# A change to a kernel

A Trainium2 kernel in raw Bass. Each change is traced through the code before it is run; then its result is given, and at the end why.

## The inputs

From the reference program:

~~~python
kernel_name = 'mk_decoder_postln_d1_seqx_r4_7557f7'
~~~

The reference program's inputs, by name, type and shape:

~~~text
x: float32 [16, 128, 1024]
ctx_4096: float32 [16, 128, 1024]
L0_attn_w_q: float32 [1024, 1024]
L0_attn_w_k: float32 [1024, 1024]
L0_attn_w_v: float32 [1024, 1024]
L0_attn_w_out: float32 [1024, 1024]
L0_xattn_weight: float32 [128, 128, 3]
L0_ffn_w_gate: float32 [2752, 1024]
L0_ffn_w_up: float32 [2752, 1024]
L0_ffn_w_down: float32 [1024, 2752]
~~~

## The kernel

This version passes the check below. Parts that the changes do not touch are left out, as marked.

~~~python
from contextlib import ExitStack
import numpy as np
import concourse.bass as bass
from concourse import mybir
P = 128
B, S, D = 16, 128, 1024
H, HD = 16, 64
KT = D // P
I = 2752
IT = -(-I // P)
HALF = 512
WCH = 16
# ... lines 13 to 16 left out
MAGIC = 12582912.0
FIT = 2.0 ** 14
FOLD = 2.0 ** -21
GROW = 2.0 ** 10
EPS_LN, EPS_Q, EPS_COS = 1e-5, 1e-5, 1e-8
# ... lines 22 to 25 left out
F16 = mybir.dt.float16
# ... lines 27 to 29 left out
AX_X = mybir.AxisListType.X
# ... lines 31 to 37 stand in the diff
class Steps:
    def __init__(self, eng, sem):
        self.eng, self.sem, self.start, self.turn, self.n = eng, sem, 0, 0, 0
    def done(self, ins):
        ins.then_inc(self.sem, 1)
        self.n += 1
        return self.n
    def wait(self, n):
        self.eng.wait_ge(self.sem, self.start + self.turn + n)
    def loop(self, turn, per):
        self.start, self.turn, self.n, self.per = self.start + self.n, turn * per, 0, per
    def end_loop(self, turns, name):
        if self.n != self.per:
            raise ValueError(f"{name}: {self.n} steps in a turn, {self.per} said")
# ... lines 52 to 58 stand in the diff
    tern_dram = nc.dram_tensor("ternary_scratch", (3 * WCH, P, CW), U8, kind="Internal").ap()
    with ExitStack() as stack:
        def sb(name, shape, dt):
            return stack.enter_context(nc.sbuf_tensor(name, shape, dt))
        def sem(name):
            return stack.enter_context(nc.semaphore(name))
        ps = stack.enter_context(nc.psum_tensor("ps", [P, 8, HALF], F32))
        idf = sb("idf", [P, P], F32)
        idb = sb("idb", [P, P], BF16)
        expo = sb("expo", [P, 2, 9], F32)
        wsc = sb("wsc", [P, 3], F32)
        magic = sb("magic", [P, 1], F32)
        weights = sb("weights", [P, 4 * KT + 2, D], F32)
# ... lines 72 to 77 left out
        gate8 = w8[:, 0:KT * I].rearrange("p (k n) -> p k n", k=KT)
        up8 = w8[:, KT * I:2 * KT * I].rearrange("p (k n) -> p k n", k=KT)
        down8 = w8[:, 2 * KT * I:2 * KT * I + IT * D].rearrange("p (k n) -> p k n", k=IT)
        over_qkv = [(2 * KT * I + IT * D) // 4]
        over_out = [3 * KT * D]
# ... lines 83 to 101 stand in the diff
        wboth = sb("wboth", [P, 2], F32)
# ... lines 103 to 118 left out
        prob = sb("prob", [P, 2, 4, P], F32)
        probT = sb("probT", [P, 2, 4, P], F32)
# ... lines 121 to 138 left out
        sims = [wch[:, 0, 0:D], wch[:, 1, 0:D], x_in[:]]
# ... lines 140 to 154 stand in the diff
        w_norm = sem("w_norm")
# ... lines 156 to 197 left out
        ffn_in = sem("ffn_in")
# ... lines 199 to 205 stand in the diff
        conv_max = sem("conv_max")
        conv_max_all = sem("conv_max_all")
        convw_ready = sem("convw_ready")
        weighed = sem("weighed")
        conv_high = sem("conv_high")
        conv_ready = sem("conv_ready")
        acc_full = sem("acc_full")
        acc_free = sem("acc_free")
        silu_ready = sem("silu_ready")
        hs_ready = sem("hs_ready")
        h_rounded = sem("h_rounded")
        hq_ready = sem("hq_ready")
        trh_full = [sem("trh_full0"), sem("trh_full1")]
# ... lines 219 to 228 stand in the diff
            return b * (SUMS // 2) + c // 2 if mode == "sum" else b * (CUTS // 2) + (PASS * (SUMS - CUTS) // 2 + c // 2)
# ... lines 230 to 235 left out
        PJ, TR, SC, OB = 0, 2, 4, 6
        TH, AC = 4, 6
# ... lines 238 to 252 left out
        def _(sp):
# ... lines 254 to 266 left out
            sp.dma_start(sim_dram[:, 0, 0:1], zrow[0:B], allow_slow_non_contiguous=True).then_inc(sims_stored, 16)
            def load_sims(n):
# ... lines 269 to 278 stand in the diff
                    idx = b * SUMS + c if mode == "sum" else (b - PASS) * CUTS + c
                    sp.dma_start(wch[:, c % 2], w_ffn[bass.ds(idx, 1)].rearrange("o p n -> p (o n)")) \
# ... lines 281 to 304 left out
                if not has_next:
# ... lines 306 to 309 left out
                    src = tern_dram[2 * WCH:3 * WCH].rearrange("r p n -> (r p n)").rearrange("(i n) -> i n", n=D)
                    full = (IT - 1) * P
                    src_t = src[0:full].rearrange("(k p) n -> p k n", p=P)
                    for lo, hi in ((0, 7), (7, 14), (14, IT - 1)):
                        sp.dma_start(down8[:, lo:hi].bitcast(U8), src_t[:, lo:hi]).then_inc(ffn_in, 16)
                    sp.dma_start(down8[0:I - full, IT - 1].bitcast(U8), src[full:I]).then_inc(ffn_in, 16)
                if has_next and not has_next2:
# ... lines 317 to 323 stand in the diff
                    load_sims(0)
# ... lines 325 to 332 left out
                if first:
                    sp.wait_ge(w_split, 4 * KT)
# ... lines 335 to 343 stand in the diff
                    dst = sim_dram[bass.ds(b, 1), row, off:off + D].rearrange("o (p t) -> p (o t)", t=8)
                    sp.dma_start(dst, cosines[:, j]).then_inc(sims_stored, 16)
                sp.wait_ge(x1_ready, b + 1)
                sp.dma_start(x1_dram[bass.ds(b, 1)].rearrange("o s d -> s (o d)"), xres).then_inc(x1_stored, 16)
# ... lines 348 to 366 stand in the diff
            def transposes(pair, tiles, first_wait=None):
                for w in range(2):
                    pe.wait_ge(tr_free[w], pair)
                    for t in range(4):
                        ins = nc.tensor.transpose(ps[:, TR + w, t * P:(t + 1) * P], tiles[4 * w + t], idf[:])
# ... lines 372 to 384 left out
            def conv(n, uses):
                if not (isinstance(uses, int) and uses == 0):
                    pe.wait_ge(pair_free[0], uses)
                for kk in range(3):
                    pe.wait_ge(conv_ready, n * 3 + (kk + 1))
                    for a, w in ((0, 0), (0, 1), (1, 0)):
                        for c in range(2):
                            ins = nc.tensor.matmul(ps[:, c], convw_parts[:, w, kk], conv_parts[:, kk, a, c * HALF:(c + 1) * HALF],
                                                   start=(kk == 0 and a + w == 0), stop=(kk == 2 and a == 1))
                ins.then_inc(pair_full[0], 1)
# ... lines 395 to 405 stand in the diff
# ... lines 406 to 415 left out
            def turn(b, mode, has_next, has_next2):
# ... lines 417 to 470 left out
                for c in range(2):
                    pe.wait_ge(pj_free[c], pj_out(b))
                    product(PJ + c, oT, w_parts[:, 3], c).then_inc(pj_full[c], 1)
                    if c == 0 and not has_next:
                        xq_T(0, 0)
            pe.wait_ge(const_in, 64)
# ... lines 477 to 526 stand in the diff
                act.wait_ge(tr_full[w], pair + 1)
                nc.scalar.copy(dst, ps[:, TR + w].rearrange("p (t n) -> p t n", t=4)).then_inc(tr_free[w], 1)
            def high_x(n):
                act.wait_ge(x_scale, n + 1)
                if not (isinstance(n, int) and n == 0):
                    act.wait_ge(pj_full[1], 3 if isinstance(n, int) and n == 1 else pj_uses(n - 1, 5) + 1)
                nc.scalar.mul(xT[:, 0].rearrange("p t n -> p (t n)"), x_in[:], xfit[:, 4:5]).then_inc(parts_high, 1)
            def v_chunk(n, c):
# ... lines 535 to 543 stand in the diff
                act.wait_ge(w_scale, m + 1)
# ... lines 545 to 555 stand in the diff
# ... lines 556 to 606 left out
                for w in range(2):
                    copy_bank(w, tr_pair(b, 3), probT[:, w])
                abs_chunk(4)
# ... lines 610 to 616 stand in the diff
                    high_x(b + 2)
                if has_next:
# ... lines 619 to 633 left out
            for n in range(4 * KT):
# ... lines 635 to 638 left out
                if n == 3 * KT + 1:
                    high_x(1)
# ... lines 641 to 664 stand in the diff
            def rope(n, j):
                dve.wait_ge(pj_full[j % 2], pj_uses(n, j) + 1)
                dve.wait_ge(roped, n * 4 + j)
                src = ps[:, PJ + j % 2]
# ... lines 669 to 706 left out
            def thresholds():
# ... lines 708 to 713 left out
                for a, half in enumerate((0.5, -0.5)):
                    s = st.done(nc.vector.tensor_scalar(thr_all[:, :, a].rearrange("p (m c) -> p m c", m=3),
                                                        wsc[:].unsqueeze(2).broadcast_to([P, 3, WCH]), half, None, ALU.mult))
                st.wait(s)
            def scale_steps(src, scale):
# ... lines 719 to 735 stand in the diff
                st.wait(st.done(power(cfit[:, 2:3], cfit[:, 1:2])))
                st.wait(st.done(nc.vector.reciprocal(cfit[:, 3:4], cfit[:, 2:3])))
                st.done(nc.vector.tensor_scalar(cfit[:, 4:5], cfit[:, 2:3], 1.0 / FIT / GROW, None, ALU.mult))
                st.wait(st.done(nc.vector.tensor_scalar(cfit[:, 3:4], cfit[:, 3:4], FIT, None, ALU.mult)))
                high, low = (convw_parts[:, a].rearrange("p k n -> p (k n)") for a in range(2))
# ... lines 741 to 777 stand in the diff
# ... lines 778 to 786 left out
            def turn(b, mode, has_next, has_next2):
# ... lines 788 to 855 left out
# ... lines 856 to 862 stand in the diff
                if has_next2:
                    x_maximum(b + 2)
# ... lines 865 to 871 stand in the diff
                    integers_x(0)
# ... lines 873 to 881 left out
# ... lines 882 to 888 stand in the diff
                                                   op0=ALU.mult, op1=ALU.add).then_inc(pj_free[c], 1)
# ... lines 890 to 893 left out
# ... lines 894 to 902 stand in the diff
# ... lines 903 to 960 left out
            st.wait(st.done(nc.vector.tensor_tensor(wboth[:, 1:2], wnorm[:, 2, 3:4], wnorm[:, 3, 3:4], ALU.mult)))
            x_undo(1)
            st.done(nc.vector.scalar_tensor_tensor(out=undo[:, 0, 0:1], in0=xfit[:, 7:8], scalar=xfit[:, 7:8],
# ... lines 964 to 1025 stand in the diff
            def rope_add(n, j):
# ... lines 1027 to 1039 left out
            def w_all(m):
                pool.wait_ge(w_norm, m + 1)
                st.wait(st.done(nc.gpsimd.partition_all_reduce(wnorm[:, m, 1:2], wnorm[:, m, 0:1], P, RADD)))
# ... lines 1043 to 1055 stand in the diff
                    rope_add(b + 1, 1)
                pool.wait_ge(ctx_loaded, b * 32 + 32)
# ... lines 1058 to 1064 stand in the diff
                    x_all(b + 2)
                if has_next:
# ... lines 1067 to 1081 left out
                if has_next and not has_next2:
                    pool.wait_ge(sims_ready, b + 1)
# ... lines 1084 to 1092 stand in the diff
                nc.gpsimd.tensor_tensor(rstd[:, 1:2], rstd[:, 0:1], expo[:, 0, 0:1], ALU.pow).then_inc(rstd_ready, 1)
# ... lines 1094 to 1107 left out
# ... lines 1108 to 1120 stand in the diff
    from concourse.bass_utils import run_bass_kernel_spmd
# ... lines 1122 to 1124 left out
    row = np.arange(P)
# ... lines 1126 to 1146 left out
~~~

## The check

Each version is built for the chip and then run in the instruction-level simulator with its race detector on. The run must end, and the outputs must be finite and agree with the reference within bounds. A version can fail by a data race, a semaphore race, a deadlock, NaN or inf, wrong values, a read of memory that it has not written, or a refusal by the build. The simulator fills memory that was never written with NaN and refuses most reads of bytes that still belong to an earlier tile. The race detector takes semaphore waits and drains, with what follows from them, as order. Queue order serves between TensorE's matmuls and transposes, except in the row-tile case below; on another engine it does not order a compute instruction's write after an earlier compute instruction's read, whatever the distance. It also counts as data races, when nothing orders them, two engines on one PSUM bank and 32-partition quadrant, reads included; two matmuls from different row tiles of one tiling mode into one bank and quadrant; and two Pool instructions in which different Q7 cores both read or both write the same 16 partitions, the cores being counted from each operand's start partition. A wait on an engine's compute instruction covers its earlier compute instructions. Most reads of SBUF or PSUM bytes last written under another tensor's name are refused, padding included.

## Change 1, to the kernel above

~~~diff
--- before.py
+++ after.py
@@ -31,7 +31,7 @@
 RADD = bass.bass_isa.ReduceOp.add
 RMAX = bass.bass_isa.ReduceOp.max
 CHUNKS = [(c * HALF, min(HALF, I - c * HALF)) for c in range(-(-I // HALF))]
-HT_USES = ((0, 6), (6, 12), (12, 17), (17, 22))
+HT_USES = ((0, 8), (8, 16), (16, 22))
 HQ_NEEDS = [-(-min(hi * P, I) * 4 // I) for _, hi in HT_USES]
 def apart(eng):
     eng.nop(nofuse=True)
@@ -52,7 +52,7 @@
         self.start, self.turn, self.n = self.start + turns * self.per, 0, 0
 DVE_TURN = {"sum": 19, "cut": 31}
 POOL_TURN = {"sum": 5, "cut": 5}
-DVE_TURN2 = 19
+DVE_ITER = 19
 def decoder(nc, x, xT_in, ctx, wqT, wkT, wvT, woT, w_ffn, conv_w, cos, sin, causal, ident, out):
     x1_dram = nc.dram_tensor("x1_scratch", (B, S, D), F32, kind="Internal").ap()
     sim_dram = nc.dram_tensor("sim_scratch", (B, 3, PITCH), F32, kind="Internal").ap()
@@ -83,19 +83,16 @@
         def over(area, words):
             area[0] += words
             return weights[:].rearrange("p j n -> p (j n)")[:, area[0] - words:area[0]]
-        convG = over(over_qkv, 4 * D).rearrange("p (j n) -> p j n", j=4)
-        conv_parts = convG[:, 0:3].rearrange("p j n -> p (j n)").bitcast(F16).rearrange("p (k a n) -> p k a n", k=3, a=2)
-        x1p = over(over_qkv, D + 2)
-        x2n = over(over_qkv, D)
-        xqT = over(over_qkv, D // 2).bitcast(BF16).rearrange("p (t n) -> p t n", n=P)
-        convw_parts = over(over_qkv, 3 * P).bitcast(F16).rearrange("p (a k n) -> p a k n", a=2, k=3)
-        hbuf = over(over_out, I)
+        convG = over(over_qkv, 3 * D).rearrange("p (j n) -> p j n", j=3)
+        conv_parts = over(over_qkv, 3 * D).bitcast(F16).rearrange("p (k a n) -> p k a n", k=3, a=2)
+        x1p_even = over(over_qkv, D + 2)
+        xqT_even = over(over_qkv, D // 2).bitcast(BF16).rearrange("p (t n) -> p t n", n=P)
+        hbufs = [over(over_out, I), over(over_out, I)]
         hq = over(over_out, IT * P // 2).bitcast(BF16)
-        hT = over(over_out, IT * P // 2).bitcast(BF16).rearrange("p (t n) -> p t n", n=P)
         silu = over(over_out, 2 * HALF).rearrange("p (a n) -> p a n", a=2)
         if over_qkv[0] > 3 * KT * D or over_out[0] > 4 * KT * D:
             raise ValueError("phase 2 buffers do not fit over the weights")
-        def hquarter(a, buf=hbuf):
+        def hquarter(a, buf):
             return buf[:, a * (I // 4):(a + 1) * (I // 4)]
         wsq = sb("wsq", [P, 4, KT], F32)
         wnorm = sb("wnorm", [P, 4, 4], F32)
@@ -140,15 +137,27 @@
         convw = rope_s[:, 0:3 * P]
         xq = rope_c[:].bitcast(BF16)
         xrnd = xT[:].rearrange("p a t n -> p (a t n)").bitcast(F32)
-        x2c, y = q, k
+        x2s, y = [q[:], k[:]], v
+        convw_parts = sb("convw_parts", [P, 2, 3, P], F16)
+        x1_odd = sb("x1_odd", [P, D + 2], F32)
+        xqT_odd = sb("xqT_odd", [P, KT, P], BF16)
+        xqTs = [xqT_even, xqT_odd[:]]
+        x1ps = [x1p_even, x1_odd[:]]
+        hT_low = probT[:].rearrange("p a t n -> p (a t n)").bitcast(BF16).rearrange("p (t n) -> p t n", n=P)
+        hT_top = prob[:].rearrange("p a t n -> p (a t n)").bitcast(BF16).rearrange("p (t n) -> p t n", n=P)
+        def hT(lo, hi):
+            return hT_low[:, lo:hi] if hi <= 16 else hT_top[:, lo - 16:hi - 16]
         cfit = sb("cfit", [P, 5], F32)
         hmax = sb("hmax", [P, 8], F32)
         amax = sb("amax", [P, 2], F32)
-        xscale = sb("xscale", [P, 4], F32)
+        xscale = sb("xscale", [P, 2, 4], F32)
         hscale = sb("hscale", [P, 4], F32)
         stats2 = sb("stats2", [P, 2, 6], F32)
         mv2 = sb("mv2", [P, 2], F32)
         rstd2 = sb("rstd2", [P, 2], F32)
+        stats3 = sb("stats3", [P, 2, 6], F32)
+        mv3 = sb("mv3", [P, 2], F32)
+        rstd3 = sb("rstd3", [P, 2], F32)
         const_in = sem("const_in")
         w_in = [[sem(f"w{m}_in{h}") for h in range(KT // 2)] for m in "qkvo"]
         w_squared = sem("w_squared")
@@ -199,7 +208,7 @@
         convw_in = sem("convw_in")
         set_up2 = sem("set_up2")
         padded = sem("padded")
-        x1_loaded = sem("x1_loaded")
+        x1_loaded = [sem("x1_loaded0"), sem("x1_loaded1")]
         sims_loaded = [sem(f"sims_loaded{kk}") for kk in range(3)]
         pair_full = [sem("pair_full0"), sem("pair_full1")]
         pair_free = [sem("pair_free0"), sem("pair_free1")]
@@ -219,10 +228,11 @@
         trh_free = [sem("trh_free0"), sem("trh_free1")]
         var2_ready = sem("var2_ready")
         rstd2_ready = sem("rstd2_ready")
+        var3_ready = sem("var3_ready")
+        rstd3_ready = sem("rstd3_ready")
         xs_ready = sem("xs_ready")
         x_rounded = sem("x_rounded")
         xq_ready = sem("xq_ready")
-        x2_copied = sem("x2_copied")
         out_ready = sem("out_ready")
         out_stored = sem("out_stored")
         def wch_uses(b, mode, c):
@@ -269,10 +279,12 @@
                 for kk in range(3):
                     for row in range(3):
                         lo, hi = (-(-max(P * r - kk, 0) // 3) for r in (row, row + 1))
-                        sp.dma_start(sims[kk][lo:hi], sim_dram[bass.ds(n, 1), row, 0:D].broadcast_to([hi - lo, D])) \
-                            .then_inc(sims_loaded[kk], 16)
-            def load_x1(n):
-                sp.dma_start(x1p[:, 1:D + 1], x1_dram[bass.ds(n, 1)].rearrange("o s d -> s (o d)")).then_inc(x1_loaded, 16)
+                        for at, to in ((lo, lo + 32), (lo + 32, hi)):
+                            sp.dma_start(sims[kk][at:to], sim_dram[bass.ds(n, 1), row, 0:D].broadcast_to([to - at, D])) \
+                                .then_inc(sims_loaded[kk], 16)
+            def load_x1(n, par):
+                sp.dma_start(x1ps[par][:, 1:D + 1], x1_dram[bass.ds(n, 1)].rearrange("o s d -> s (o d)")) \
+                    .then_inc(x1_loaded[par], 16)
             def turn(b, mode, has_next, has_next2):
                 def w_load(c):
                     sp.wait_ge(wch_free[c % 2], wch_uses(b, mode, c))
@@ -317,7 +329,7 @@
                     for w in range(2):
                         sp.wait_ge(pj_full[w], pj_uses(B - 1, 5) + 1)
                         sp.wait_ge(tern_stored[w], 16 * 3 * WCH // 2)
-                    load_x1(0)
+                    load_x1(0, 0)
                     sp.wait_ge(roped, 4 * B)
                     sp.dma_start(convw, conv_w).then_inc(convw_in, 16)
                     sp.wait_ge(parts_ready, B)
@@ -335,9 +347,8 @@
                     residual_load()
                 if not has_next:
                     sp.wait_ge(weighed, 3)
+                    load_x1(1, 1)
                     load_sims(1)
-                    sp.wait_ge(pair_free[0], 1)
-                    load_x1(1)
                 sp.wait_ge(sims_ready, b + 1)
                 for j, row in ((0, 1), (1, 2), (1, 0)):
                     off = 1 if row == 0 else 0
@@ -348,19 +359,29 @@
             turns(sp, turn)
             sp.wait_ge(x1_stored, 16 * B)
             sp.wait_ge(sims_stored, 16 * (3 * B + 1))
-            def turn2(i, load):
+            sp.wait_ge(pair_free[0], 1)
+            load_x1(2, 0)
+            sp.wait_ge(weighed, 6)
+            load_sims(2)
+            def store_out(n):
+                sp.wait_ge(out_ready, n + 1)
+                sp.dma_start(out[bass.ds(n, 1)].rearrange("o s d -> s (o d)"), y[:]).then_inc(out_stored, 16)
+            def turn2(i, par, first=False, load=True):
                 if load:
-                    sp.wait_ge(weighed, i * 3 + 6)
-                    load_sims(i + 2)
-                    sp.wait_ge(pair_free[0], i * 4 + 5)
-                    load_x1(i + 2)
-                sp.wait_ge(out_ready, i + 1)
-                sp.dma_start(out[bass.ds(i, 1)].rearrange("o s d -> s (o d)"), y[:]).then_inc(out_stored, 16)
-            turn2(0, True)
-            with sp.Fori(1, B - 2) as i:
-                turn2(i, True)
-            turn2(B - 2, False)
-            turn2(B - 1, False)
+                    sp.wait_ge(pair_free[0], i * 4 + 3)
+                    load_x1(i + 3, 1 - par)
+                if not first:
+                    store_out(i - 1)
+                if load:
+                    sp.wait_ge(weighed, i * 3 + 9)
+                    load_sims(i + 3)
+            turn2(0, 0, first=True)
+            with sp.Fori(0, 6) as j:
+                turn2(j * 2 + 1, 1)
+                turn2(j * 2 + 2, 0)
+            for i in range(B - 3, B):
+                turn2(i, i % 2, load=False)
+            store_out(B - 1)
             sp.wait_ge(out_stored, 16 * B)
         @block.tensor
         def _(pe):
@@ -395,11 +416,11 @@
             def xq_T(n, uses):
                 pe.wait_ge(xq_ready, n + 1)
                 if not (isinstance(uses, int) and uses == 0):
-                    pe.wait_ge(pair_free[1], uses)
-                bank = ps[:, 2].bitcast(BF16)
+                    pe.wait_ge(trh_free[0], uses)
+                bank = ps[:, TH].bitcast(BF16)
                 for t in range(KT):
                     ins = nc.tensor.transpose(bank[:, t * P:(t + 1) * P], xq[:, t * P:(t + 1) * P], idb[:])
-                ins.then_inc(pair_full[1], 1)
+                ins.then_inc(trh_full[0], 1)
             def first_qkv(m):
                 pe.wait_ge(parts_ready, 1)
                 for half in range(2):
@@ -477,50 +498,65 @@
             for m in range(3):
                 first_qkv(m)
             turns(pe, turn)
-            def turn2(i, has_next):
-                pe.wait_ge(pair_free[1], i * 4 + 1)
-                for c, (at, n) in enumerate(CHUNKS):
-                    w = c % 2
-                    pe.wait_ge(pair_free[w], i * 4 + (1 + c // 2))
-                    apart(pe)
-                    for a, w8m in enumerate((gate8, up8)):
-                        for t in range(KT):
-                            ins = nc.tensor.matmul(ps[:, 2 * w + a, 0:n], xqT[:, t], w8m[:, t, at:at + n],
-                                                   start=(t == 0), stop=(t == KT - 1))
-                    ins.then_inc(pair_full[w], 1)
-                if has_next:
-                    conv(i + 1, i * 4 + 4)
-                if isinstance(i, int) and i == 0:
+            def chunk(c, w, uses, par):
+                at, n = CHUNKS[c]
+                if not (isinstance(uses, int) and uses == 0):
+                    pe.wait_ge(pair_free[w], uses)
+                apart(pe)
+                for a, w8m in enumerate((gate8, up8)):
+                    for t in range(KT):
+                        ins = nc.tensor.matmul(ps[:, 2 * w + a, 0:n], xqTs[par][:, t], w8m[:, t, at:at + n],
+                                               start=(t == 0), stop=(t == KT - 1))
+                ins.then_inc(pair_full[w], 1)
+            def turn2(i, par, has_next=True):
+                more = 1 if has_next else 0
+                if has_next:
+                    conv(i + 1, i * 4 + 2)
+                chunk(2, 1, i * 3 + 1, par)
+                chunk(3, 0, i * 4 + (2 + more), par)
+                chunk(4, 1, i * 3 + 2, par)
+                if has_next:
+                    xq_T(i + 1, i * 2 + 1)
+                chunk(5, 0, i * 4 + (3 + more), par)
+                if has_next:
+                    pe.wait_ge(trh_free[0], i * 2 + 2)
+                    chunk(0, 1, i * 3 + 3, 1 - par)
+                    chunk(1, 0, i * 4 + 5, 1 - par)
+                first = isinstance(i, int) and i == 0
+                if first:
                     pe.wait_ge(padded, 1)
+                h_uses = (i * 2, i * 2 + (1 + more), i * 2 + 1)
                 for u, (lo, hi) in enumerate(HT_USES):
-                    w = u % 2
-                    if not (isinstance(i, int) and i == 0 and u < 2):
-                        pe.wait_ge(trh_free[w], i * 2 + u // 2)
+                    w = 1 - u % 2
+                    if not (first and u == 0):
+                        pe.wait_ge(trh_free[w], h_uses[u])
                     pe.wait_ge(hq_ready, i * 4 + HQ_NEEDS[u])
                     bank = ps[:, TH + w].bitcast(BF16)
                     for t in range(lo, hi):
                         ins = nc.tensor.transpose(bank[:, (t - lo) * P:(t - lo + 1) * P], hq[:, t * P:(t + 1) * P], idb[:])
                     ins.then_inc(trh_full[w], 1)
-                if not (isinstance(i, int) and i == 0):
+                if not first:
                     pe.wait_ge(acc_free, i)
-                for t in range(IT):
-                    if t in (0, 12):
-                        for w in range(2):
-                            pe.wait_ge(trh_free[w], i * 2 + (1 if t == 0 else 2))
-                        apart(pe)
-                    if t == 19 and has_next:
-                        xq_T(i + 1, i * 4 + 4)
-                    for c in range(2):
-                        ins = nc.tensor.matmul(ps[:, AC + c], hT[:, t], down8[:, t, c * HALF:(c + 1) * HALF],
-                                               start=(t == 0), stop=(t == IT - 1))
+                for u, (lo, hi) in enumerate(HT_USES):
+                    pe.wait_ge(trh_free[1 - u % 2], h_uses[u] + 1)
+                    apart(pe)
+                    tiles = hT(lo, hi)
+                    for t in range(lo, hi):
+                        for c in range(2):
+                            ins = nc.tensor.matmul(ps[:, AC + c], tiles[:, t - lo], down8[:, t, c * HALF:(c + 1) * HALF],
+                                                   start=(t == 0), stop=(t == IT - 1))
                 ins.then_inc(acc_full, 1)
+            pe.wait_ge(ffn_in, 16 * 8)
+            pe.wait_ge(trh_free[0], 1)
+            chunk(0, 1, 0, 0)
             for c in range(2):
                 pe.wait_ge(pj_free[c], pj_out(B - 1) + 1)
-            pe.wait_ge(ffn_in, 16 * 8)
-            turn2(0, True)
-            with pe.Fori(1, B - 1) as i:
-                turn2(i, True)
-            turn2(B - 1, False)
+            chunk(1, 0, 1, 0)
+            turn2(0, 0)
+            with pe.Fori(0, 7) as j:
+                turn2(j * 2 + 1, 1)
+                turn2(j * 2 + 2, 0)
+            turn2(B - 1, 1, has_next=False)
         @block.scalar
         def _(act):
             def copy_bank(w, pair, dst):
@@ -535,9 +571,9 @@
                 act.wait_ge(pj_full[c], pj_uses(n, 4 + c) + 1)
                 act.wait_ge(pv_full, n * 2)
                 nc.scalar.mul(v[:, c * HALF:(c + 1) * HALF], ps[:, PJ + c], FOLD).then_inc(pj_free[c], 1)
-            def round_x(n):
+            def round_x(n, par):
                 act.wait_ge(xs_ready, n + 1)
-                nc.scalar.activation(xrnd, x2n, ACT.Identity, scale=xscale[:, 0:1], bias=magic[:, 0:1]) \
+                nc.scalar.activation(xrnd, x2s[par], ACT.Identity, scale=xscale[:, par, 0:1], bias=magic[:, 0:1]) \
                     .then_inc(x_rounded, 1)
             def high_w(n):
                 m, t = n // KT, n % KT
@@ -545,11 +581,11 @@
                 if n >= 2:
                     act.wait_ge(w_split, n - 1)
                 nc.scalar.mul(w_parts[:, m, t, 0], weights[:, n + 2], wnorm[:, m, 2:3]).then_inc(w_high, 1)
-            def conv_high_part(n, kk):
+            def conv_high_part(n, kk, conv_uses=None):
+                if conv_uses is not None:
+                    act.wait_ge(pair_full[0], conv_uses)
                 act.wait_ge(weighed, n * 3 + (kk + 1))
-                if not (isinstance(n, int) and n == 0 and kk == 0):
-                    act.wait_ge(conv_ready, n * 3 + kk)
-                nc.scalar.copy(conv_parts[:, kk, 0], convG[:, kk + 1]).then_inc(conv_high, 1)
+                nc.scalar.mul(conv_parts[:, kk, 0], convG[:, kk], GROW).then_inc(conv_high, 1)
             def turn(b, mode, has_next, has_next2):
                 def high_wo(t):
                     if isinstance(b, int) and b == 0:
@@ -610,7 +646,9 @@
                 abs_chunk(5)
                 oT_high_part(1)
                 if last:
-                    round_x(0)
+                    round_x(0, 0)
+                    for kk in range(3):
+                        conv_high_part(1, kk, 1)
                 if has_next:
                     v_chunk(b + 1, 0)
                 if has_next2:
@@ -641,24 +679,41 @@
                     v_chunk(0, 0)
                     v_chunk(0, 1)
             turns(act, turn)
-            def turn2(i, has_next):
-                for c, (at, n) in enumerate(CHUNKS):
-                    w = c % 2
-                    act.wait_ge(pair_full[w], i * 4 + (2 + c // 2))
-                    nc.scalar.activation(silu[:, w, 0:n], ps[:, 2 * w, 0:n], ACT.Silu, scale=xscale[:, 1:2]) \
-                        .then_inc(silu_ready, 1)
-                    if has_next and 1 <= c <= 3:
-                        conv_high_part(i + 1, c - 1)
+            def gate(c, w, uses, par):
+                n = CHUNKS[c][1]
+                act.wait_ge(pair_full[w], uses + 1)
+                nc.scalar.activation(silu[:, w, 0:n], ps[:, 2 * w, 0:n], ACT.Silu, scale=xscale[:, par, 1:2]) \
+                    .then_inc(silu_ready, 1)
+            def turn2(i, par, has_next=True, has_next2=True):
+                more = 1 if has_next else 0
+                gate(2, 1, i * 3 + 1, par)
+                if has_next:
+                    round_x(i + 1, 1 - par)
+                gate(3, 0, i * 4 + (2 + more), par)
+                if has_next2:
+                    conv_high_part(i + 2, 0, i * 4 + 3)
+                gate(4, 1, i * 3 + 2, par)
+                gate(5, 0, i * 4 + (3 + more), par)
                 act.wait_ge(hs_ready, i + 1)
                 for a in (0, 2):
-                    nc.scalar.activation(hquarter(a), hquarter(a), ACT.Identity,
+                    nc.scalar.activation(hquarter(a, hbufs[par]), hquarter(a, hbufs[par]), ACT.Identity,
                                          scale=hscale[:, 0:1], bias=magic[:, 0:1]).then_inc(h_rounded, 1)
                 if has_next:
-                    round_x(i + 1)
-            turn2(0, True)
-            with act.Fori(1, B - 1) as i:
-                turn2(i, True)
-            turn2(B - 1, False)
+                    gate(0, 1, i * 3 + 3, 1 - par)
+                if has_next2:
+                    conv_high_part(i + 2, 1, i * 4 + 3)
+                if has_next:
+                    gate(1, 0, i * 4 + 5, 1 - par)
+                if has_next2:
+                    conv_high_part(i + 2, 2, i * 4 + 3)
+            gate(0, 1, 0, 0)
+            gate(1, 0, 1, 0)
+            turn2(0, 0)
+            with act.Fori(0, 6) as j:
+                turn2(j * 2 + 1, 1)
+                turn2(j * 2 + 2, 0)
+            for i in range(B - 3, B):
+                turn2(i, i % 2, i < B - 1, i < B - 2)
         @block.vector
         def _(dve):
             st = Steps(dve, dve_steps)
@@ -719,17 +774,14 @@
                 st.wait(st.done(nc.vector.tensor_reduce(amax[:, 0:1], src, AX_X, ALU.max, apply_absolute_value=True)))
                 st.wait(st.done(nc.vector.tensor_scalar(amax[:, 1:2], amax[:, 0:1], EPS_Q, 1.0 / 127.0, ALU.max, ALU.mult)))
                 return nc.vector.reciprocal(scale, amax[:, 1:2])
-            def norm_sums(buf):
+            def norm_sums(buf, stats_, mv_, rstd_, var_ready_):
                 for c in range(2):
-                    s = st.done(nc.vector.bn_stats(stats2[:, c], buf[:, c * HALF:(c + 1) * HALF]))
+                    s = st.done(nc.vector.bn_stats(stats_[:, c], buf[:, c * HALF:(c + 1) * HALF]))
                 st.wait(s)
                 apart(dve)
-                s = st.done(nc.vector.bn_aggr(mv2[:], stats2[:].rearrange("p a b -> p (a b)")))
-                st.wait(s)
-                nc.vector.tensor_scalar(rstd2[:, 0:1], mv2[:, 1:2], EPS_LN, None, ALU.add).then_inc(var2_ready, 1)
-            def norm_out(buf, n):
-                dve.wait_ge(rstd2_ready, n)
-                return nc.vector.tensor_scalar(buf, buf, mv2[:, 0:1], rstd2[:, 1:2], ALU.subtract, ALU.mult)
+                s = st.done(nc.vector.bn_aggr(mv_[:], stats_[:].rearrange("p a b -> p (a b)")))
+                st.wait(s)
+                nc.vector.tensor_scalar(rstd_[:, 0:1], mv_[:, 1:2], EPS_LN, None, ALU.add).then_inc(var_ready_, 1)
             def convw_factors():
                 dve.wait_ge(conv_max_all, 1)
                 st.wait(st.done(nc.vector.tensor_scalar(cfit[:, 1:2], cfit[:, 1:2], 1e-30, None, ALU.max)))
@@ -741,37 +793,34 @@
                 st.wait(st.done(nc.vector.tensor_scalar(high, convw, cfit[:, 3:4], None, ALU.mult)))
                 nc.vector.scalar_tensor_tensor(out=low, in0=convw, scalar=cfit[:, 3:4], in1=high, op0=ALU.mult,
                                                op1=ALU.subtract).then_inc(convw_ready, 1)
-            def weigh(n, kk):
+            def first_weigh(kk):
                 if kk == 0:
-                    dve.wait_ge(x1_loaded, n * 16 + 16)
-                    if not (isinstance(n, int) and n == 0):
-                        dve.wait_ge(conv_ready, n * 3)
-                dve.wait_ge(sims_loaded[kk], n * 48 + 48)
-                nc.vector.scalar_tensor_tensor(out=convG[:, kk + 1], in0=x1p[:, kk:kk + D], scalar=GROW, in1=sims[kk],
-                                               op0=ALU.mult, op1=ALU.mult).then_inc(weighed, 1)
+                    dve.wait_ge(x1_loaded[0], 16)
+                dve.wait_ge(sims_loaded[kk], 96)
+                nc.vector.tensor_tensor(convG[:, kk], x1ps[0][:, kk:kk + D], sims[kk], ALU.mult).then_inc(weighed, 1)
             def conv_low_part(n, kk):
                 dve.wait_ge(conv_high, n * 3 + (kk + 1))
-                nc.vector.tensor_tensor(conv_parts[:, kk, 1], convG[:, kk + 1], conv_parts[:, kk, 0], ALU.subtract) \
-                    .then_inc(conv_ready, 1)
-            def residual(n, uses):
+                nc.vector.scalar_tensor_tensor(out=conv_parts[:, kk, 1], in0=convG[:, kk], scalar=GROW, in1=conv_parts[:, kk, 0],
+                                               op0=ALU.mult, op1=ALU.subtract).then_inc(conv_ready, 1)
+            def residual(par, uses):
                 dve.wait_ge(pair_full[0], uses + 1)
-                if not (isinstance(n, int) and n == 0):
-                    dve.wait_ge(x2_copied, n)
-                nc.vector.scalar_tensor_tensor(out=x2n, in0=ps[:, 0:2].rearrange("p a n -> p (a n)"), scalar=cfit[:, 4:5],
-                                               in1=x1p[:, 1:D + 1], op0=ALU.mult, op1=ALU.add) \
+                nc.vector.scalar_tensor_tensor(out=x2s[par], in0=ps[:, 0:2].rearrange("p a n -> p (a n)"), scalar=cfit[:, 4:5],
+                                               in1=x1ps[par][:, 1:D + 1], op0=ALU.mult, op1=ALU.add) \
                     .then_inc(pair_free[0], 1)
                 dve.wait_ge(pair_free[0], uses + 1)
-            def scale_x(norms):
-                st.wait(st.done(norm_out(x2n, norms)))
-                scale_steps(x2n, xscale[:, 0:1])
-                nc.vector.tensor_scalar(xscale[:, 1:3], wsc[:, 0:2], amax[:, 1:2], None, ALU.mult).then_inc(xs_ready, 1)
+                norm_sums(x2s[par], stats2, mv2, rstd2, var2_ready)
+            def scale_x(n, par):
+                dve.wait_ge(rstd2_ready, n + 1)
+                st.wait(st.done(nc.vector.tensor_scalar(x2s[par], x2s[par], mv2[:, 0:1], rstd2[:, 1:2], ALU.subtract, ALU.mult)))
+                scale_steps(x2s[par], xscale[:, par, 0:1])
+                nc.vector.tensor_scalar(xscale[:, par, 1:3], wsc[:, 0:2], amax[:, 1:2], None, ALU.mult).then_inc(xs_ready, 1)
             def integers_x(n):
                 dve.wait_ge(x_rounded, n + 1)
                 nc.vector.tensor_scalar(xq, xrnd, MAGIC, 127.0, ALU.subtract, ALU.min).then_inc(xq_ready, 1)
-            def xqT_out(uses):
-                dve.wait_ge(pair_full[1], uses + 1)
-                nc.vector.tensor_scalar(xqT, ps[:, 2].bitcast(BF16).rearrange("p (t n) -> p t n", n=P), -128.0, None,
-                                        ALU.max).then_inc(pair_free[1], 1)
+            def xqT_out(par, uses):
+                dve.wait_ge(trh_full[0], uses + 1)
+                nc.vector.tensor_scalar(xqTs[par], ps[:, TH].bitcast(BF16).rearrange("p (t n) -> p t n", n=P), -128.0, None,
+                                        ALU.max).then_inc(trh_free[0], 1)
             def split_w(m, tiles):
                 for t in tiles:
                     n = KT * m + t
@@ -856,7 +905,6 @@
                 oT_low_part(0)
                 if last:
                     residual(0, 0)
-                    norm_sums(x2n)
                 cut_chunk(1)
                 if has_next:
                     rope(b + 1, 3)
@@ -865,7 +913,7 @@
                 cut_chunk(2)
                 if last:
                     oT_low_part(1)
-                    scale_x(1)
+                    scale_x(0, 0)
                 dve.wait_ge(ctx_mult, b + 1)
                 nc.vector.reduce_sum(dot[:], sq[:, 0:8], AX_X).then_inc(dots_ready, 1)
                 if last:
@@ -882,7 +930,7 @@
                 dve.wait_ge(xres_loaded, b * 16 + 16)
                 for c in range(2):
                     if c == 1 and not has_next:
-                        xqT_out(0)
+                        xqT_out(0, 0)
                     dve.wait_ge(pj_full[c], pj_out(b) + 1)
                     half = xres[:, c * HALF:(c + 1) * HALF]
                     nc.vector.scalar_tensor_tensor(out=half, in0=ps[:, PJ + c], scalar=undo[:, 0, 1:2], in1=half,
@@ -894,9 +942,9 @@
                     if c == 0 and has_next and not has_next2:
                         dve.wait_ge(convw_in, 16)
                         nc.vector.tensor_reduce(cfit[:, 0:1], convw, AX_X, ALU.max, apply_absolute_value=True).then_inc(conv_max, 1)
-                        dve.wait_ge(set_up2, 2)
+                        dve.wait_ge(set_up2, 4)
                         for kk in range(3):
-                            weigh(0, kk)
+                            first_weigh(kk)
                 if has_next:
                     st.wait(st.done(nc.vector.tensor_copy(undo[:, 0], undo[:, 1])))
                 if has_next2:
@@ -964,62 +1012,82 @@
                                                    in1=wboth[:, 0:1], op0=ALU.mult, op1=ALU.mult))
             st.wait(st.done(nc.vector.tensor_tensor(undo[:, 0, 1:2], xfit[:, 7:8], wboth[:, 1:2], ALU.mult)))
             turns(dve, turn, st, thresholds, DVE_TURN)
-            def turn2(i, has_next):
-                def h_max(c):
-                    at, n = CHUNKS[c]
-                    dve.wait_ge(pair_free[c % 2], i * 4 + (2 + c // 2))
-                    return st.done(nc.vector.tensor_reduce(hmax[:, c:c + 1], hbuf[:, at:at + n], AX_X, ALU.max,
-                                                           apply_absolute_value=True))
-                for c, (at, n) in enumerate(CHUNKS):
-                    w = c % 2
-                    dve.wait_ge(silu_ready, i * len(CHUNKS) + (c + 1))
-                    nc.vector.scalar_tensor_tensor(out=hbuf[:, at:at + n], in0=ps[:, 2 * w + 1, 0:n], scalar=xscale[:, 2:3],
-                                                   in1=silu[:, w, 0:n], op0=ALU.mult, op1=ALU.mult).then_inc(pair_free[w], 1)
-                    if has_next and 1 <= c <= 3:
-                        conv_low_part(i + 1, c - 1)
-                    if has_next and c <= 2:
-                        weigh(i + 1, c)
-                    s = h_max(c)
-                st.wait(s)
+            for kk in range(3):
+                conv_low_part(1, kk)
+            def evict(c, w, nth, uses, par):
+                at, n = CHUNKS[c]
+                h = hbufs[par][:, at:at + n]
+                dve.wait_ge(silu_ready, nth)
+                nc.vector.scalar_tensor_tensor(out=h, in0=ps[:, 2 * w + 1, 0:n], scalar=xscale[:, par, 2:3],
+                                               in1=silu[:, w, 0:n], op0=ALU.mult, op1=ALU.mult).then_inc(pair_free[w], 1)
+                dve.wait_ge(pair_free[w], uses + 1)
+                return st.done(nc.vector.tensor_reduce(hmax[:, c:c + 1], h, AX_X, ALU.max, apply_absolute_value=True))
+            def y_sums(n, par):
+                dve.wait_ge(acc_full, n + 1)
+                if not (isinstance(n, int) and n == 0):
+                    dve.wait_ge(out_stored, n * 16)
+                nc.vector.scalar_tensor_tensor(out=y[:], in0=ps[:, AC:AC + 2].rearrange("p a n -> p (a n)"),
+                                               scalar=hscale[:, 1:2], in1=x2s[par], op0=ALU.mult, op1=ALU.add) \
+                    .then_inc(acc_free, 1)
+                dve.wait_ge(acc_free, n + 1)
+                norm_sums(y, stats3, mv3, rstd3, var3_ready)
+            def y_norm(n):
+                dve.wait_ge(rstd3_ready, n + 1)
+                nc.vector.tensor_scalar(y[:], y[:], mv3[:, 0:1], rstd3[:, 1:2], ALU.subtract, ALU.mult).then_inc(out_ready, 1)
+            def turn2(i, par, first=False, has_next=True, has_next2=True):
+                more = 1 if has_next else 0
+                if not first:
+                    y_sums(i - 1, 1 - par)
+                if has_next:
+                    residual(1 - par, i * 4 + 2)
+                if not first:
+                    y_norm(i - 1)
+                if has_next:
+                    scale_x(i + 1, 1 - par)
+                evict(2, 1, i * 6 + 3, i * 3 + 1, par)
+                if has_next:
+                    integers_x(i + 1)
+                evict(3, 0, i * 6 + 4, i * 4 + (2 + more), par)
+                if has_next:
+                    xqT_out(1 - par, i * 2 + 1)
+                evict(4, 1, i * 6 + 5, i * 3 + 2, par)
+                st.wait(evict(5, 0, i * 6 + 6, i * 4 + (3 + more), par))
                 scale_steps(hmax[:, 0:len(CHUNKS)], hscale[:, 0:1]).then_inc(hs_ready, 1)
                 dve.wait_ge(hs_ready, i + 1)
                 nc.vector.tensor_scalar(hscale[:, 1:2], amax[:, 1:2], wsc[:, 2:3], None, ALU.mult)
+                h = hbufs[par]
                 for a in (1, 3):
-                    s = st.done(nc.vector.tensor_scalar(hquarter(a), hquarter(a), hscale[:, 0:1], MAGIC, ALU.mult, ALU.add))
+                    s = st.done(nc.vector.tensor_scalar(hquarter(a, h), hquarter(a, h), hscale[:, 0:1], MAGIC, ALU.mult, ALU.add))
                 for a in range(4):
                     if a % 2 == 0:
                         dve.wait_ge(h_rounded, i * 2 + (a // 2 + 1))
                     elif a == 1:
                         st.wait(s)
-                    nc.vector.tensor_scalar(hquarter(a, hq), hquarter(a), MAGIC, 127.0, ALU.subtract, ALU.min) \
+                    nc.vector.tensor_scalar(hquarter(a, hq), hquarter(a, h), MAGIC, 127.0, ALU.subtract, ALU.min) \
                         .then_inc(hq_ready, 1)
+                h_uses = (i * 2, i * 2 + (1 + more), i * 2 + 1)
                 for u, (lo, hi) in enumerate(HT_USES):
-                    w = u % 2
-                    if u == 2 and has_next:
-                        residual(i + 1, i * 4 + 4)
-                        norm_sums(x2n)
-                    dve.wait_ge(trh_full[w], i * 2 + (u // 2 + 1))
+                    w = 1 - u % 2
+                    if has_next and u < 2:
+                        evict(u, 1 - u, i * 6 + (7 + u), i * 3 + 3 if u == 0 else i * 4 + 5, 1 - par)
+                    dve.wait_ge(trh_full[w], h_uses[u] + 1)
                     src = ps[:, TH + w].bitcast(BF16)[:, 0:(hi - lo) * P].rearrange("p (t n) -> p t n", n=P)
-                    nc.vector.tensor_scalar(hT[:, lo:hi], src, -128.0, None, ALU.max).then_inc(trh_free[w], 1)
-                if has_next:
-                    scale_x(i * 2 + 2)
-                    integers_x(i + 1)
-                    xqT_out(i * 4 + 4)
-                dve.wait_ge(acc_full, i + 1)
-                dve.wait_ge(out_stored, i * 16)
-                dve.wait_ge(x2_copied, i + 1)
-                nc.vector.scalar_tensor_tensor(out=y[:], in0=ps[:, AC:AC + 2].rearrange("p a n -> p (a n)"),
-                                               scalar=hscale[:, 1:2], in1=x2c[:], op0=ALU.mult, op1=ALU.add) \
-                    .then_inc(acc_free, 1)
-                dve.wait_ge(acc_free, i + 1)
-                norm_sums(y)
-                norm_out(y[:], i * 2 + 3 if has_next else 2 * B).then_inc(out_ready, 1)
-            turn2(0, True)
-            with dve.Fori(1, B - 1) as i:
-                st.loop(i - 1, DVE_TURN2)
-                turn2(i, True)
-            st.end_loop(B - 2, "phase 2")
-            turn2(B - 1, False)
+                    nc.vector.tensor_scalar(hT(lo, hi), src, -128.0, None, ALU.max).then_inc(trh_free[w], 1)
+                if has_next2:
+                    for kk in range(3):
+                        conv_low_part(i + 2, kk)
+            evict(0, 1, 1, 0, 0)
+            evict(1, 0, 2, 1, 0)
+            turn2(0, 0, first=True)
+            with dve.Fori(0, 6) as j:
+                st.loop(j, 2 * DVE_ITER)
+                turn2(j * 2 + 1, 1)
+                turn2(j * 2 + 2, 0)
+            st.end_loop(6, "phase 2")
+            for i in range(B - 3, B):
+                turn2(i, i % 2, has_next=i < B - 1, has_next2=i < B - 2)
+            y_sums(B - 1, (B - 1) % 2)
+            y_norm(B - 1)
         @block.gpsimd
         def _(pool):
             st = Steps(pool, pool_steps)
@@ -1043,13 +1111,18 @@
                 st.wait(st.done(nc.gpsimd.tensor_scalar(wnorm[:, m, 1:2], wnorm[:, m, 1:2], 1e-36, None, ALU.max)))
                 st.wait(st.done(nc.gpsimd.tensor_tensor(wnorm[:, m, 2:3], wnorm[:, m, 1:2], expo[:, 0, 0:1], ALU.pow)))
                 nc.gpsimd.tensor_tensor(wnorm[:, m, 1:2], wnorm[:, m, 1:2], wnorm[:, m, 2:3], ALU.mult).then_inc(w_norm_all, 1)
-            def rstd_out(n):
-                pool.wait_ge(var2_ready, n)
+            def rstd_x(n):
+                pool.wait_ge(var2_ready, n + 1)
                 nc.gpsimd.tensor_tensor(rstd2[:, 1:2], rstd2[:, 0:1], expo[:, 0, 0:1], ALU.pow).then_inc(rstd2_ready, 1)
-            def copy_x2(n):
-                pool.wait_ge(xs_ready, n + 1)
-                apart(pool)
-                nc.gpsimd.tensor_copy(x2c[:], x2n).then_inc(x2_copied, 1)
+            def rstd_y(n):
+                pool.wait_ge(var3_ready, n + 1)
+                nc.gpsimd.tensor_tensor(rstd3[:, 1:2], rstd3[:, 0:1], expo[:, 0, 0:1], ALU.pow).then_inc(rstd3_ready, 1)
+            def weigh(n, par, kk, turn):
+                if kk == 0:
+                    pool.wait_ge(x1_loaded[par], turn * 16 + 16)
+                pool.wait_ge(sims_loaded[kk], n * 96 + 96)
+                pool.wait_ge(conv_ready, n * 3 + (kk - 2))
+                nc.gpsimd.tensor_tensor(convG[:, kk], x1ps[par][:, kk:kk + D], sims[kk], ALU.mult).then_inc(weighed, 1)
             def turn(b, mode, has_next, has_next2):
                 if has_next:
                     rope_add(b + 1, 0)
@@ -1058,7 +1131,7 @@
                 pool.wait_ge(norms_ready, b + 1)
                 nc.gpsimd.tensor_tensor(sq[:, 0:8], ctx9[:, 0:8], ctx9[:, 1:9], ALU.mult).then_inc(ctx_mult, 1)
                 if not has_next:
-                    rstd_out(1)
+                    rstd_x(0)
                 if has_next:
                     rope_add(b + 1, 2)
                 if has_next2:
@@ -1084,9 +1157,10 @@
                     for w in range(2):
                         pool.wait_ge(pj_full[w], pj_uses(B - 1, 5) + 1)
                     st.wait(st.done(nc.gpsimd.memset(down8[64:P, IT - 1], 0.0)))
-                    nc.gpsimd.memset(x1p[:, 0:1], 0.0).then_inc(set_up2, 1)
-                    nc.gpsimd.memset(x1p[:, D + 1:D + 2], 0.0).then_inc(set_up2, 1)
-                    pool.wait_ge(set_up2, 2)
+                    for buf in x1ps:
+                        nc.gpsimd.memset(buf[:, 0:1], 0.0).then_inc(set_up2, 1)
+                        nc.gpsimd.memset(buf[:, D + 1:D + 2], 0.0).then_inc(set_up2, 1)
+                    pool.wait_ge(set_up2, 4)
                     pool.wait_ge(conv_max, 1)
                     nc.gpsimd.partition_all_reduce(cfit[:, 1:2], cfit[:, 0:1], P, RMAX).then_inc(conv_max_all, 1)
                 pool.wait_ge(var_ready, b + 1)
@@ -1108,13 +1182,27 @@
             turns(pool, turn, st, abs_total, POOL_TURN)
             pool.wait_ge(pj_full[1], pj_out(B - 1) + 1)
             nc.gpsimd.memset(hq[:, I:IT * P], 0.0).then_inc(padded, 1)
-            copy_x2(0)
-            with pool.Fori(0, B - 1) as i:
-                rstd_out(i * 2 + 2)
-                rstd_out(i * 2 + 3)
-                pool.wait_ge(acc_free, i + 1)
-                copy_x2(i + 1)
-            rstd_out(2 * B)
+            for kk in range(3):
+                weigh(1, 1, kk, 0)
+            def turn2(i, par, first=False, has_next=True, pair=None):
+                if not first:
+                    rstd_y(i - 1)
+                if pair is not None:
+                    weigh(i + 2, par, 0, pair)
+                if has_next:
+                    rstd_x(i + 1)
+                if pair is not None:
+                    pool.wait_ge(xq_ready, i + 2)
+                    weigh(i + 2, par, 1, pair)
+                    weigh(i + 2, par, 2, pair)
+            turn2(0, 0, first=True, pair=1)
+            with pool.Fori(0, 6) as j:
+                turn2(j * 2 + 1, 1, pair=j + 1)
+                turn2(j * 2 + 2, 0, pair=j + 2)
+            turn2(B - 3, 1, pair=B // 2 - 1)
+            turn2(B - 2, 0)
+            turn2(B - 1, 1, has_next=False)
+            rstd_y(B - 1)
 def kernel(x, ctx_4096, L0_attn_w_q, L0_attn_w_k, L0_attn_w_v, L0_attn_w_out, L0_xattn_weight, L0_ffn_w_gate,
            L0_ffn_w_up, L0_ffn_w_down):
     import concourse.bacc as bacc
~~~

### Trace

**Step 1. The diff, hunk by hunk.**
- HT_USES: three groups of up to 8 tiles. DVE_TURN2 becomes DVE_ITER (19).
- Overlays: convG 3*D, conv_parts separate, x1p_even, xqT_even, two hbufs, hq, silu.
- New or renamed: x2s=[q,k], y=v, convw_parts, x1_odd, xqT_odd, hT over probT/prob, xscale per parity, stats3/mv3/rstd3.
- Semaphores: x1_loaded pair, var3_ready, rstd3_ready; x2_copied goes.
- SP: sims DMAs split (96 per load), loads run three ahead, stores a turn late.
- PE: xq_T on bank 4 with trh[0]; chunks 0 and 1 of the next turn run early.
- Act: gate, round_x, conv_high_part with a conv count.
- DVE: evict, y_sums, y_norm, residual by parity; loops of two turns.
- Pool: weigh moved here, four pad memsets, rstd_x and rstd_y.

**Step 2. Overlay space.** w8 takes (2·8·2752+22·1024)/4 = 16640 words. Adding 3072, 3072, 1026 and 512 gives 24322, under 24576. From 24576: 5504+1408+1024 reaches 32512, under 32768. hT_low holds 2048 bf16 = 16 tiles; hT_top holds tiles 16 to 21. A group of 8 tiles is 1024 bf16 = 2048 B, one bank exactly. Separate tensors grow by about 7.7 KB; the total is not printed and cannot be formed.

**Step 3. pair[0] counts.** Order: conv(0)=1, chunk1=2, then per turn conv, chunk3, chunk5, chunk1. Turn 0: 3,4,5,6. `conv(i + 1, i * 4 + 2)` waits 2; chunk 3 waits 3, chunk 5 waits 4, chunk 1 waits 5. Turn 7 begins at 30, equal to i*4+2. Turn 15 begins at 62, has no conv, and `more`=0 makes 62 and 63. All match act, residual and evict.

**Step 4. pair[1] and trh counts.** pair[1]: chunk0=1; per turn chunk2 (3i+1), chunk4 (3i+2), chunk0 (3i+3). trh[0]: xq_T(0)=1, then xq_T at 2i+1 and group u=1 at 2i+2; in turn 15, 31. trh[1]: 2i and 2i+1. silu_ready: prologue 1,2; turn i gives 6i+3 to 6i+8, as the evicts ask.

**Step 5. SP loads.** After the turns, `wait_ge(pair_free[0], 1)` then load_x1(2,0): residual(0) has read the even buffer. Turn i waits 4i+3, which residual(i+1) posts, before refilling parity 1-par with i+3. load_sims(i+3) waits weighed 3i+9, the third weigh of i+2. Turns 1 to 12 run in the loop, the last load being 15. Pool's x1_loaded targets: weigh(2) 32 on even, weigh(3) 32 on odd, weigh(15) 128 on odd, eight loads. No two loads of one sims semaphore overlap, so partial increments of two loads never mix.

**Step 6. convG and conv_parts.** Can weigh(n) overwrite convG[kk] early? It waits conv_ready n*3+kk-2, posted by conv_low_part(n-1,kk), which itself followed the act read. Can conv_high_part(i+2) overwrite parts PE reads? It waits pair_full[0] at 4i+3, which is conv(i+1). Closed. The scaling is consistent: GROW is applied on both the high and the low part, and cfit 4 divides it out.

**Step 7. Deadlock around the last phase 1 turn.** Act waits weighed 4..6 inside its last turn. Pool posts those after pj_full[1] of the last product. That product needs oT_high_part(1), already issued by act, and xq_T(0), which needs round_x(0,0), issued before the wait. SP issued load_sims(1) after weighed 3. No printed line makes the product need later act work; lines 619 to 633 are left out.

**Step 8. Deadlock in turn i.** DVE: y_sums needs acc_full i (PE turn i-1). scale_x needs rstd_x, behind weigh(i+2,0), whose sims came in SP turn i-1 and whose conv_ready came from DVE turn i-1. Is round_x blocked by gate 2? Chunk 2 needs only evict(0) of turn i-1. Chunk 3 needs residual; xq_T needs evict(2) and integers_x; chunks 0 and 1 need evicts 4 and 5 and xqT_out. Act's second conv_high part waits on Pool after xq_ready i+2, already posted. SP's store_out(i-1) needs y_norm(i-1), early in DVE's turn. No cycle.

**Step 9. DVE reuse, where queue order orders nothing.** x2s[1-par] is rewritten by residual after y_sums read it: `dve.wait_ge(acc_free, n + 1)` stands between. hbufs[1-par] was read by the hq writes of turn i-1: PE waited hq_ready and acc_full came back. hT and hq are covered by that same acc_full. mv3 is rewritten only after out_stored, which follows y_norm. mv2 is covered by the st.wait in scale_x. xscale[par] is written before xs_ready, and x_rounded returns it to DVE before evict reads. hscale[:,1:2] is followed by the quarters' st.wait. amax likewise, with evict(5)'s wait before the h scale.

**Step 10. Step count.** 3+3 for the two norm sums, 3 in scale_x, 4 evicts, 2 scale steps, 2 quarters, 2 evicts: 19. Two turns are 38, as `2 * DVE_ITER`. The loop has 6 trips, turns 1 to 12.

**Step 11. First writes on reused memory.** chunk(0,1,0,0) writes banks 2 and 3, where act copied probT. trh_free[0]≥1 follows round_x(0), issued after those copies; completion of an act instruction covers its earlier ones. xq_T(0) on bank 4 follows xq_ready, long after the scores became probabilities. Banks 0 and 1 wait pj_free for the residual reads. The odd pads are memset and `wait_ge(set_up2, 4)` passes before any weigh. hq's pad columns wait on padded. HQ_NEEDS become 2,3,4: 1376≥1024, 2064≥2048.

**Step 12. Operands.** Pool reads and writes SBUF only in weigh; the Trainium skill's PSUM page bars it from PSUM, and no new Pool line has such an operand. v is written by column halves up to D; its dtype is on an unprinted line. The F32 probT it multiplies is consistent with F32, which y needs.

**Step 13. Weighing.** No fault follows from the printed lines. The riskiest new access is Pool's weigh into convG beside the act and DVE splits, closed by `pool.wait_ge(conv_ready, n * 3 + (kk - 2))`. The remaining doubts are the unseen SBUF total, v's dtype and the act tail. The forecast is a pass.

Verdict before the run: it passes the check (chance of passing: 80 in 100).

### Result

The version passed the check. It also gave the right result on a Trainium2 chip.

## Why change 1 passed

A near version failed with a data race:

~~~text
RaceCondition: Single-core race (core 0)
WRITE(weights) without proper synchronization with prior op READ(weights) which is PE instruction #4237, but this WRITE is only synchronized with PE instructions through #4228.
Prior Instruction I-2688 :  PE Matmult out=[dt.float32@ps_set+512:[[4096, 128], [1, 192]]] in=[dt.float8e4@weights_set+24576:[[139264, 128], [1, 192]], dt.bfloat16@weights_set+47620:[[69632, 128], [1, 128]]] start_tensor_calc=True stop_tensor_calc=False tile_size=(128, 128) tile_position=(0, 0) 
[cut]
~~~

From that version to this one:

~~~diff
--- before.py
+++ after.py
@@ -87,5 +87,5 @@
         conv_parts = over(over_qkv, 3 * D).bitcast(F16).rearrange("p (k a n) -> p k a n", k=3, a=2)
         x1p_even = over(over_qkv, D + 2)
-        xqT = over(over_qkv, D // 2).bitcast(BF16).rearrange("p (t n) -> p t n", n=P)
+        xqT_even = over(over_qkv, D // 2).bitcast(BF16).rearrange("p (t n) -> p t n", n=P)
         hbufs = [over(over_out, I), over(over_out, I)]
         hq = over(over_out, IT * P // 2).bitcast(BF16)
@@ -141,4 +141,6 @@
         convw_parts = sb("convw_parts", [P, 2, 3, P], F16)
         x1_odd = sb("x1_odd", [P, D + 2], F32)
+        xqT_odd = sb("xqT_odd", [P, KT, P], BF16)
+        xqTs = [xqT_even, xqT_odd[:]]
         x1ps = [x1p_even, x1_odd[:]]
         hT_low = probT[:].rearrange("p a t n -> p (a t n)").bitcast(BF16).rearrange("p (t n) -> p t n", n=P)
@@ -497,42 +499,5 @@
                 first_qkv(m)
             turns(pe, turn)
-            def turn2(i, has_next):
-                pe.wait_ge(pair_free[1], i * 4 + 1)
-                for c, (at, n) in enumerate(CHUNKS):
-                    w = c % 2
-                    pe.wait_ge(pair_free[w], i * 4 + (1 + c // 2))
-                    apart(pe)
-                    for a, w8m in enumerate((gate8, up8)):
-                        for t in range(KT):
-                            ins = nc.tensor.matmul(ps[:, 2 * w + a, 0:n], xqT[:, t], w8m[:, t, at:at + n],
-                                                   start=(t == 0), stop=(t == KT - 1))
-                    ins.then_inc(pair_full[w], 1)
-                if has_next:
-                    conv(i + 1, i * 4 + 4)
-                if isinstance(i, int) and i == 0:
-                    pe.wait_ge(padded, 1)
-                for u, (lo, hi) in enumerate(HT_USES):
-                    w = u % 2
-                    if not (isinstance(i, int) and i == 0 and u < 2):
-                        pe.wait_ge(trh_free[w], i * 2 + u // 2)
-                    pe.wait_ge(hq_ready, i * 4 + HQ_NEEDS[u])
-                    bank = ps[:, TH + w].bitcast(BF16)
-                    for t in range(lo, hi):
-                        ins = nc.tensor.transpose(bank[:, (t - lo) * P:(t - lo + 1) * P], hq[:, t * P:(t + 1) * P], idb[:])
-                    ins.then_inc(trh_full[w], 1)
-                if not (isinstance(i, int) and i == 0):
-                    pe.wait_ge(acc_free, i)
-                for t in range(IT):
-                    if t in (0, 12):
-                        for w in range(2):
-                            pe.wait_ge(trh_free[w], i * 2 + (1 if t == 0 else 2))
-                        apart(pe)
-                    if t == 19 and has_next:
-                        xq_T(i + 1, i * 4 + 4)
-                    for c in range(2):
-                        ins = nc.tensor.matmul(ps[:, AC + c], hT[:, t], down8[:, t, c * HALF:(c + 1) * HALF],
-                                               start=(t == 0), stop=(t == IT - 1))
-                ins.then_inc(acc_full, 1)
-            def chunk(c, w, uses):
+            def chunk(c, w, uses, par):
                 at, n = CHUNKS[c]
                 if not (isinstance(uses, int) and uses == 0):
@@ -541,21 +506,21 @@
                 for a, w8m in enumerate((gate8, up8)):
                     for t in range(KT):
-                        ins = nc.tensor.matmul(ps[:, 2 * w + a, 0:n], xqT[:, t], w8m[:, t, at:at + n],
+                        ins = nc.tensor.matmul(ps[:, 2 * w + a, 0:n], xqTs[par][:, t], w8m[:, t, at:at + n],
                                                start=(t == 0), stop=(t == KT - 1))
                 ins.then_inc(pair_full[w], 1)
-            def turn2(i, has_next=True):
+            def turn2(i, par, has_next=True):
                 more = 1 if has_next else 0
                 if has_next:
                     conv(i + 1, i * 4 + 2)
-                chunk(2, 1, i * 3 + 1)
-                chunk(3, 0, i * 4 + (2 + more))
-                chunk(4, 1, i * 3 + 2)
+                chunk(2, 1, i * 3 + 1, par)
+                chunk(3, 0, i * 4 + (2 + more), par)
+                chunk(4, 1, i * 3 + 2, par)
                 if has_next:
                     xq_T(i + 1, i * 2 + 1)
-                chunk(5, 0, i * 4 + (3 + more))
+                chunk(5, 0, i * 4 + (3 + more), par)
                 if has_next:
                     pe.wait_ge(trh_free[0], i * 2 + 2)
-                    chunk(0, 1, i * 3 + 3)
-                    chunk(1, 0, i * 4 + 5)
+                    chunk(0, 1, i * 3 + 3, 1 - par)
+                    chunk(1, 0, i * 4 + 5, 1 - par)
                 first = isinstance(i, int) and i == 0
                 if first:
@@ -584,13 +549,13 @@
             pe.wait_ge(ffn_in, 16 * 8)
             pe.wait_ge(trh_free[0], 1)
-            chunk(0, 1, 0)
+            chunk(0, 1, 0, 0)
             for c in range(2):
                 pe.wait_ge(pj_free[c], pj_out(B - 1) + 1)
-            chunk(1, 0, 1)
-            turn2(0)
+            chunk(1, 0, 1, 0)
+            turn2(0, 0)
             with pe.Fori(0, 7) as j:
-                turn2(j * 2 + 1)
-                turn2(j * 2 + 2)
-            turn2(B - 1, has_next=False)
+                turn2(j * 2 + 1, 1)
+                turn2(j * 2 + 2, 0)
+            turn2(B - 1, 1, has_next=False)
         @block.scalar
         def _(act):
@@ -853,7 +818,7 @@
                 dve.wait_ge(x_rounded, n + 1)
                 nc.vector.tensor_scalar(xq, xrnd, MAGIC, 127.0, ALU.subtract, ALU.min).then_inc(xq_ready, 1)
-            def xqT_out(uses):
+            def xqT_out(par, uses):
                 dve.wait_ge(trh_full[0], uses + 1)
-                nc.vector.tensor_scalar(xqT, ps[:, TH].bitcast(BF16).rearrange("p (t n) -> p t n", n=P), -128.0, None,
+                nc.vector.tensor_scalar(xqTs[par], ps[:, TH].bitcast(BF16).rearrange("p (t n) -> p t n", n=P), -128.0, None,
                                         ALU.max).then_inc(trh_free[0], 1)
             def split_w(m, tiles):
@@ -966,5 +931,5 @@
                 for c in range(2):
                     if c == 1 and not has_next:
-                        xqT_out(0)
+                        xqT_out(0, 0)
                     dve.wait_ge(pj_full[c], pj_out(b) + 1)
                     half = xres[:, c * HALF:(c + 1) * HALF]
@@ -1085,5 +1050,5 @@
                 evict(3, 0, i * 6 + 4, i * 4 + (2 + more), par)
                 if has_next:
-                    xqT_out(i * 2 + 1)
+                    xqT_out(1 - par, i * 2 + 1)
                 evict(4, 1, i * 6 + 5, i * 3 + 2, par)
                 st.wait(evict(5, 0, i * 6 + 6, i * 4 + (3 + more), par))
~~~

The easiest place to break is the rewrite of the transposed activations. PE turn i issues `chunk(4, ...)`, `xq_T(i + 1, ...)`, then `chunk(5, ...)`. DVE's `xqT_out` waits only `trh_full[0]`, so it is ordered after the transposes but not after chunk 5, which still reads turn i's operand.

The near version had one `xqT`. Its message fits that pair. The read has 192 columns (2752 - 5·512) into bank 1, chunk 5's up product. The fp8 offset 24576 is 22016 + 2560. The bf16 offset 47620 is twice 16640 + 3072 + 3072 + 1026 words, the start of `xqT`. The write was ordered only through #4228, likely xq_T's last transpose; the message does not name the writer, but `xqT_out` is the only printed instruction that writes `xqT`.

Here `xqT_out(1 - par, i * 2 + 1)` writes the other buffer. Its last reader is chunk 5 of turn i-1, issued on PE before this turn's `xq_T`, so the same `trh_full[0]` wait covers it. In the other direction, `pe.wait_ge(trh_free[0], i * 2 + 2)` stands before chunks 0 and 1 of the next turn. The kernel before the change could keep one buffer because xq_T came at `t == 19`, after all six chunks. The rule comes from the message and the stated check: a write on another engine needs a wait that covers the earlier read.

The trace in hindsight. The forecast was right, but no step tested the rewrite of `xqTs[1 - par]` against chunk 5. Steps 4 and 8 counted the semaphores around it, and step 9's reuse list leaves it out. Step 13 named Pool's weigh as the riskiest access; its closing line holds, but the near run failed elsewhere.

Step 8 is false in "Chunk 2 needs only evict(0) of turn i-1": it is also queued behind `conv(i + 1, i * 4 + 2)`, which waits `conv_ready` up to 3i+6 and `pair_free[0]` at 4i+2. Both are posted in DVE turn i-1 (before turn 0 where i is 0), so no cycle follows.

Step 9 names the right wait for `x2s[1-par]`. `dve.wait_ge(acc_full, n + 1)` stands before the read in `y_sums`; the wait between that read and the rewrite in `residual` is `dve.wait_ge(acc_free, n + 1)`. The order it claims does hold.

The other counts hold, 19 steps a turn included. Steps 7 and 12 leaned on left-out lines. The pass settles the SBUF total, v's dtype and the tail of phase 1.

To carry over. When a software pipeline moves the producer of the next turn's operand ahead of the current turn's last matmuls, check that the wait before the overwrite covers the last reader of that buffer, also where the buffers alternate by parity.
